# Semaphores for the DMA loads and stores of the first Mamba phase, with the context loads counted per buffer

A Trainium2 kernel in raw Bass, reviewed for correctness before it was run.

## The reference

~~~python
import numpy as np
import jax
import jax.numpy as jnp
def _softmax(x, axis=-1):
    return jax.nn.softmax(x, axis=axis)
def _gelu(x):
    return jax.nn.gelu(x, approximate=True)
def _silu(x):
    return jax.nn.silu(x)
def _sigmoid(x):
    return jax.nn.sigmoid(x)
def _layernorm(x, axis=-1, eps=1e-05):
    m = jnp.mean(x, axis=axis, keepdims=True)
    v = jnp.var(x, axis=axis, keepdims=True)
    return (x - m) / jnp.sqrt(v + eps)
def _scatter_add(tgt, idx, src, axis=0):
    return tgt.at[idx].add(src)
def _segment_sum(src, seg, n):
    return jax.ops.segment_sum(src, seg, n)
kernel_name = 'mk_flamingo_gated_d1_seqx_r2_793fd1'
def setup_inputs(seed: int=0):
    np.random.seed(seed)
    _w = jnp.asarray
    def _rec_inputs():
        import jax
        import jax.numpy as jnp
        _rk = jax.random.key(seed)
        x = 4.136e-05 + 0.9999 * jax.random.normal(jax.random.fold_in(_rk, 1), (4, 1024, 1024), jnp.float32)
        _lenS = 1024 - jax.random.randint(jax.random.fold_in(_rk, 7), (4,), 0, max(1, 1024 // 4) + 1, jnp.int32)
        _lenS2 = 1024 - jax.random.randint(jax.random.fold_in(_rk, 8), (4,), 0, max(1, 1024 // 4) + 1, jnp.int32)
        _ctx_1024P = jax.random.normal(jax.random.fold_in(_rk, 11), (4, 16, 512), jnp.float32)
        _ctx_1024c = jax.random.dirichlet(jax.random.fold_in(_rk, 511), 0.3 * jnp.ones((16,), jnp.float32), (4, 1024))
        _ctx_1024t = jnp.einsum('bsk,bkd->bsd', _ctx_1024c, _ctx_1024P)
        _ctx_1024t = _ctx_1024t * jax.lax.rsqrt(jnp.mean(jnp.square(_ctx_1024t)) + 1e-12) * 0.953939
        ctx_1024 = -0.000292821 + 1.00034 * (_ctx_1024t + 0.3 * jax.random.normal(jax.random.fold_in(_rk, 611), (4, 1024, 512), jnp.float32))
        _g = jax.random.normal(jax.random.fold_in(_rk, 9001), (2, 1), jnp.float32)
        _g = jnp.sign(_g) * jnp.maximum(jnp.abs(_g), 1.0) + (_g == 0) * 1.0
        g_xattn = _g[0]
        g_ffn = _g[1]
        return (x, ctx_1024, g_xattn, g_ffn)
    x, ctx_1024, g_xattn, g_ffn = _rec_inputs()
    def _L0_xattn_setup():
        import jax, jax.numpy as jnp
        import numpy as np
        import math
        B, L, DM = (2, 1024, 512)
        DS, DC, EXP = (16, 4, 2)
        DI = EXP * DM
        DR = math.ceil(DM / 16)
        DT_MIN, DT_MAX, DT_FLOOR = (0.001, 0.1, 0.0001)
        def _ssm_forward(hidden_states, z, in_proj_w, conv_w, conv_b, x_proj_w, dt_proj_w, dt_proj_b, A_log, D):
            b = hidden_states.shape[0]
            x = jnp.einsum('ed,bld->bel', in_proj_w, hidden_states)
            xp = jnp.pad(x, ((0, 0), (0, 0), (DC - 1, 0)))
            xc = jax.lax.conv_general_dilated(xp, conv_w[:, None, :], window_strides=(1,), padding='VALID', dimension_numbers=('NCH', 'OIH', 'NCH'), feature_group_count=DI)
            u = jax.nn.silu(xc + conv_b[None, :, None])
            x_dbl = jnp.einsum('ke,bel->bkl', x_proj_w, u)
            dt_lo = x_dbl[:, :DR]
            Bm = x_dbl[:, DR:DR + DS]
            Cm = x_dbl[:, DR + DS:]
            delta = jax.nn.softplus(jnp.einsum('er,brl->bel', dt_proj_w, dt_lo) + dt_proj_b[None, :, None])
            A = -jnp.exp(A_log)
            def step(state, xs):
                d_t, B_t, C_t, u_t = xs
                dA = jnp.exp(d_t[..., None] * A)
                state = state * dA + (d_t * u_t)[..., None] * B_t[:, None, :]
                y_t = jnp.einsum('ben,bn->be', state, C_t)
                return (state, y_t)
            xs = (jnp.moveaxis(delta, -1, 0), jnp.moveaxis(Bm, -1, 0), jnp.moveaxis(Cm, -1, 0), jnp.moveaxis(u, -1, 0))
            state0 = jnp.zeros((b, DI, DS), delta.dtype)
            _, ys = jax.lax.scan(step, state0, xs)
            y = jnp.moveaxis(ys, 0, -1)
            y = y + D[None, :, None] * u
            y = y * jax.nn.silu(z)
            return jnp.swapaxes(y, 1, 2)
        key = jax.random.key(seed)
        ks = jax.random.split(key, 8)
        hidden_states = jax.random.normal(ks[0], (B, L, DM), jnp.float32)
        z = jax.random.normal(ks[1], (B, DI, L), jnp.float32)
        in_proj_w = jax.random.normal(ks[2], (DI, DM), jnp.float32) * DM ** (-0.5)
        conv_w = jax.random.normal(ks[3], (DI, DC), jnp.float32) * DC ** (-0.5)
        conv_b = jnp.zeros((DI,), jnp.float32)
        x_proj_w = jax.random.normal(ks[4], (DR + 2 * DS, DI), jnp.float32) * DI ** (-0.5)
        dt_std = DR ** (-0.5)
        dt_proj_w = jax.random.uniform(ks[5], (DI, DR), jnp.float32, -dt_std, dt_std)
        dt = jnp.exp(jax.random.uniform(ks[6], (DI,), jnp.float32) * (math.log(DT_MAX) - math.log(DT_MIN)) + math.log(DT_MIN))
        dt = jnp.clip(dt, DT_FLOOR)
        dt_proj_b = dt + jnp.log(-jnp.expm1(-dt))
        A_log = jnp.log(jnp.broadcast_to(jnp.arange(1, DS + 1, dtype=jnp.float32), (DI, DS)))
        D = jnp.ones((DI,), jnp.float32)
        return dict(hidden_states=hidden_states, z=z, in_proj_w=in_proj_w, conv_w=conv_w, conv_b=conv_b, x_proj_w=x_proj_w, dt_proj_w=dt_proj_w, dt_proj_b=dt_proj_b, A_log=A_log, D=D)
    _L0_xattn_all = _L0_xattn_setup()
    _L0_xattn_in = {k: v for k, v in _L0_xattn_all.items() if k in ('in_proj_w', 'conv_w', 'conv_b', 'x_proj_w', 'dt_proj_w', 'dt_proj_b', 'A_log', 'D')}
    del _L0_xattn_all
    def _L0_ffn_setup():
        import jax, jax.numpy as jnp
        import numpy as np
        E = 32
        K = 4
        G = 4
        TG = 2
        H = 1024
        F = 512
        FS = 1024
        SCALE = 2.0
        B, S = (2, 512)
        N = B * S
        CAP = 2 * (N * K // E)
        def _gate(x, gate_w, gate_bias):
            logits = x @ gate_w.T
            scores = jax.nn.sigmoid(logits)
            sc = scores + gate_bias
            n = x.shape[0]
            grp = sc.reshape(n, G, E // G)
            group_scores = jax.lax.top_k(grp, 2)[0].sum(-1)
            _, gidx = jax.lax.top_k(group_scores, TG)
            gmask = jnp.zeros((n, G), sc.dtype).at[jnp.arange(n)[:, None], gidx].set(1.0)
            smask = jnp.repeat(gmask, E // G, axis=1)
            tmp = jnp.where(smask > 0, sc, 0.0)
            _, topk_idx = jax.lax.top_k(tmp, K)
            topk_w = jnp.take_along_axis(scores, topk_idx, axis=1)
            topk_w = topk_w / (topk_w.sum(-1, keepdims=True) + 1e-20)
            return (topk_idx, topk_w * SCALE)
        def _moe(x, topk_idx, topk_w, w1, w2, w3):
            n = x.shape[0]
            flat_e = topk_idx.reshape(-1)
            oh = jax.nn.one_hot(flat_e, E, dtype=jnp.int32)
            pos = (jnp.cumsum(oh, axis=0) * oh).sum(-1) - 1
            keep = pos < CAP
            slot = jnp.where(keep, pos, CAP)
            x_rep = jnp.repeat(x, K, axis=0)
            buf = jnp.zeros((E, CAP, H), x.dtype).at[flat_e, slot].set(x_rep, mode='drop')
            h = jax.nn.silu(jnp.einsum('ech,ehf->ecf', buf, w1)) * jnp.einsum('ech,ehf->ecf', buf, w3)
            ob = jnp.einsum('ecf,efh->ech', h, w2)
            y = ob[flat_e, jnp.minimum(slot, CAP - 1)]
            y = jnp.where(keep[:, None], y, 0.0)
            return (y.reshape(n, K, H) * topk_w[:, :, None]).sum(1)
        key = jax.random.key(seed)
        ks = jax.random.split(key, 9)
        w = 0.02
        return {'hidden_states': jax.random.normal(ks[0], (B, S, H), jnp.float32), 'gate_w': jax.random.normal(ks[1], (E, H), jnp.float32) * w, 'gate_bias': jax.random.normal(ks[2], (E,), jnp.float32) * w, 'w1': jax.random.normal(ks[3], (E, H, F), jnp.float32) * w, 'w2': jax.random.normal(ks[4], (E, F, H), jnp.float32) * w, 'w3': jax.random.normal(ks[5], (E, H, F), jnp.float32) * w, 'shared_gate': jax.random.normal(ks[6], (H, FS), jnp.float32) * w, 'shared_up': jax.random.normal(ks[7], (H, FS), jnp.float32) * w, 'shared_down': jax.random.normal(ks[8], (FS, H), jnp.float32) * w}
    _L0_ffn_all = _L0_ffn_setup()
    _L0_ffn_in = {k: v for k, v in _L0_ffn_all.items() if k in ('gate_w', 'gate_bias', 'w1', 'w2', 'w3', 'shared_gate', 'shared_up', 'shared_down')}
    del _L0_ffn_all
    return {'x': x, 'ctx_1024': ctx_1024, 'g_xattn': g_xattn, 'g_ffn': g_ffn, 'L0_xattn_in_proj_w': _L0_xattn_in['in_proj_w'], 'L0_xattn_conv_w': _L0_xattn_in['conv_w'], 'L0_xattn_conv_b': _L0_xattn_in['conv_b'], 'L0_xattn_x_proj_w': _L0_xattn_in['x_proj_w'], 'L0_xattn_dt_proj_w': _L0_xattn_in['dt_proj_w'], 'L0_xattn_dt_proj_b': _L0_xattn_in['dt_proj_b'], 'L0_xattn_A_log': _L0_xattn_in['A_log'], 'L0_xattn_D': _L0_xattn_in['D'], 'L0_ffn_gate_w': _L0_ffn_in['gate_w'], 'L0_ffn_gate_bias': _L0_ffn_in['gate_bias'], 'L0_ffn_w1': _L0_ffn_in['w1'], 'L0_ffn_w2': _L0_ffn_in['w2'], 'L0_ffn_w3': _L0_ffn_in['w3'], 'L0_ffn_shared_gate': _L0_ffn_in['shared_gate'], 'L0_ffn_shared_up': _L0_ffn_in['shared_up'], 'L0_ffn_shared_down': _L0_ffn_in['shared_down']}
def reference(x, ctx_1024, g_xattn, g_ffn, L0_xattn_in_proj_w, L0_xattn_conv_w, L0_xattn_conv_b, L0_xattn_x_proj_w, L0_xattn_dt_proj_w, L0_xattn_dt_proj_b, L0_xattn_A_log, L0_xattn_D, L0_ffn_gate_w, L0_ffn_gate_bias, L0_ffn_w1, L0_ffn_w2, L0_ffn_w3, L0_ffn_shared_gate, L0_ffn_shared_up, L0_ffn_shared_down):
    import jax
    import jax.numpy as jnp
    def _L0_xattn_ref(hidden_states, z, in_proj_w, conv_w, conv_b, x_proj_w, dt_proj_w, dt_proj_b, A_log, D):
        import jax, jax.numpy as jnp
        import numpy as np
        import math
        B, L, DM = (2, 1024, 512)
        DS, DC, EXP = (16, 4, 2)
        DI = EXP * DM
        DR = math.ceil(DM / 16)
        DT_MIN, DT_MAX, DT_FLOOR = (0.001, 0.1, 0.0001)
        def _ssm_forward(hidden_states, z, in_proj_w, conv_w, conv_b, x_proj_w, dt_proj_w, dt_proj_b, A_log, D):
            b = hidden_states.shape[0]
            x = jnp.einsum('ed,bld->bel', in_proj_w, hidden_states)
            xp = jnp.pad(x, ((0, 0), (0, 0), (DC - 1, 0)))
            xc = jax.lax.conv_general_dilated(xp, conv_w[:, None, :], window_strides=(1,), padding='VALID', dimension_numbers=('NCH', 'OIH', 'NCH'), feature_group_count=DI)
            u = jax.nn.silu(xc + conv_b[None, :, None])
            x_dbl = jnp.einsum('ke,bel->bkl', x_proj_w, u)
            dt_lo = x_dbl[:, :DR]
            Bm = x_dbl[:, DR:DR + DS]
            Cm = x_dbl[:, DR + DS:]
            delta = jax.nn.softplus(jnp.einsum('er,brl->bel', dt_proj_w, dt_lo) + dt_proj_b[None, :, None])
            A = -jnp.exp(A_log)
            def step(state, xs):
                d_t, B_t, C_t, u_t = xs
                dA = jnp.exp(d_t[..., None] * A)
                state = state * dA + (d_t * u_t)[..., None] * B_t[:, None, :]
                y_t = jnp.einsum('ben,bn->be', state, C_t)
                return (state, y_t)
            xs = (jnp.moveaxis(delta, -1, 0), jnp.moveaxis(Bm, -1, 0), jnp.moveaxis(Cm, -1, 0), jnp.moveaxis(u, -1, 0))
            state0 = jnp.zeros((b, DI, DS), delta.dtype)
            _, ys = jax.lax.scan(step, state0, xs)
            y = jnp.moveaxis(ys, 0, -1)
            y = y + D[None, :, None] * u
            y = y * jax.nn.silu(z)
            return jnp.swapaxes(y, 1, 2)
        return _ssm_forward(hidden_states, z, in_proj_w, conv_w, conv_b, x_proj_w, dt_proj_w, dt_proj_b, A_log, D)
    def _L0_ffn_ref(hidden_states, gate_w, gate_bias, w1, w2, w3, shared_gate, shared_up, shared_down):
        import jax, jax.numpy as jnp
        import numpy as np
        E = 32
        K = 4
        G = 4
        TG = 2
        H = 1024
        F = 512
        FS = 1024
        SCALE = 2.0
        B, S = (2, 512)
        N = B * S
        CAP = 2 * (N * K // E)
        def _gate(x, gate_w, gate_bias):
            logits = x @ gate_w.T
            scores = jax.nn.sigmoid(logits)
            sc = scores + gate_bias
            n = x.shape[0]
            grp = sc.reshape(n, G, E // G)
            group_scores = jax.lax.top_k(grp, 2)[0].sum(-1)
            _, gidx = jax.lax.top_k(group_scores, TG)
            gmask = jnp.zeros((n, G), sc.dtype).at[jnp.arange(n)[:, None], gidx].set(1.0)
            smask = jnp.repeat(gmask, E // G, axis=1)
            tmp = jnp.where(smask > 0, sc, 0.0)
            _, topk_idx = jax.lax.top_k(tmp, K)
            topk_w = jnp.take_along_axis(scores, topk_idx, axis=1)
            topk_w = topk_w / (topk_w.sum(-1, keepdims=True) + 1e-20)
            return (topk_idx, topk_w * SCALE)
        def _moe(x, topk_idx, topk_w, w1, w2, w3):
            n = x.shape[0]
            flat_e = topk_idx.reshape(-1)
            oh = jax.nn.one_hot(flat_e, E, dtype=jnp.int32)
            pos = (jnp.cumsum(oh, axis=0) * oh).sum(-1) - 1
            keep = pos < CAP
            slot = jnp.where(keep, pos, CAP)
            x_rep = jnp.repeat(x, K, axis=0)
            buf = jnp.zeros((E, CAP, H), x.dtype).at[flat_e, slot].set(x_rep, mode='drop')
            h = jax.nn.silu(jnp.einsum('ech,ehf->ecf', buf, w1)) * jnp.einsum('ech,ehf->ecf', buf, w3)
            ob = jnp.einsum('ecf,efh->ech', h, w2)
            y = ob[flat_e, jnp.minimum(slot, CAP - 1)]
            y = jnp.where(keep[:, None], y, 0.0)
            return (y.reshape(n, K, H) * topk_w[:, :, None]).sum(1)
        b, s, h = hidden_states.shape
        x = hidden_states.reshape(-1, h)
        topk_idx, topk_w = _gate(x, gate_w, gate_bias)
        out = _moe(x, topk_idx, topk_w, w1, w2, w3)
        shared = jax.nn.silu(x @ shared_gate) * (x @ shared_up) @ shared_down
        return (out + shared).reshape(b, s, h)
    x = x + jnp.tanh(g_xattn[0]) * _L0_xattn_ref(ctx_1024, _layernorm(x, axis=-1), L0_xattn_in_proj_w, L0_xattn_conv_w, L0_xattn_conv_b, L0_xattn_x_proj_w, L0_xattn_dt_proj_w, L0_xattn_dt_proj_b, L0_xattn_A_log, L0_xattn_D)
    x = x + jnp.tanh(g_ffn[0]) * _L0_ffn_ref(_layernorm(x, axis=-1), L0_ffn_gate_w, L0_ffn_gate_bias, L0_ffn_w1, L0_ffn_w2, L0_ffn_w3, L0_ffn_shared_gate, L0_ffn_shared_up, L0_ffn_shared_down)
    return x
_drawn_inputs = setup_inputs
def setup_inputs(seed=0):
    import zlib
    import numpy as np
    out = dict(_drawn_inputs(seed))
    spreads = {'L0_xattn_conv_b': (0.0, 0.1), 'L0_xattn_D': (1.0, 0.2)}
    factors = {'L0_xattn_dt_proj_w': 4.68}
    for name, (base, spread) in spreads.items():
        noise = np.random.default_rng([zlib.crc32(name.encode()), seed]).standard_normal(out[name].shape)
        drawn = base * np.exp(spread * noise) if base else spread * noise
        out[name] = jnp.asarray(drawn.astype(out[name].dtype))
    for name, factor in factors.items():
        out[name] = (out[name] * factor).astype(out[name].dtype)
    return out
~~~

## The kernel before

This version failed with a semaphore race:

~~~text
SemaphoreRace: PE (I-582) waits for semaphore $103 p1_ctx_loaded >= 16, which can be met by SP (I-64) (incremented it to 16) and also by SP (I-70) (incremented it to 32): on hardware the wait may pass after either.
~~~

Parts that the change does not touch are left out, as marked.

~~~python
from contextlib import ExitStack
import concourse.bass as bass
from concourse import mybir
P = 128
B, L, DM = 4, 1024, 512
DI, NST, DR, DC = 1024, 16, 32, 4
H, F, FS = 1024, 512, 1024
NE, TOPK, NG, TG = 32, 4, 4, 2
CAP = 2 * (2 * 512 * TOPK // NE)
NT = B * L
SCALE, EPS = 2.0, 1e-5
ET = DI // P
KD = DM // P
KH = H // P
TT = NT // P
ST = NE * CAP // P
TPE = CAP // P
HB = 512
NEWTON = 3
ROOT = 3 + 3 * NEWTON
CHOICE = 21
ROUTE = CHOICE + 5
DROPPED = 1 << 16
TB = 32
NC = L // TB
GN = 4
NH = NST // 2
BAND = 8
ROW = NC * NH
SKEW = 2 * BAND * ROW + ROW
ALU = mybir.AluOpType
ACT = mybir.ActivationFunctionType
F32 = mybir.dt.float32
F32R = mybir.dt.float32r
I32 = mybir.dt.int32
U32 = mybir.dt.uint32
AX = mybir.AxisListType.X
def after(eng, sem, value):
    if isinstance(value, int):
        if value > 0:
            eng.wait_ge(sem, value)
    else:
        assert value.min_val > 0
        eng.wait_ge(sem, value)
def turns(eng, n, body, last=False, first=1):
    for i in range(first):
        body(i)
    with eng.Fori(first, n - last) as i:
        body(i)
    if last:
        body(n - 1)
class Semaphores(list):
    def __init__(self, nc, ctx):
        self.nc = nc
        ctx.callback(self.give_back)
    def give_back(self):
        self.nc.clear_and_free_semaphores(self)
        self.nc.all_engine_barrier()
    def __call__(self, name):
        self.append(self.nc.alloc_semaphore(name))
        return self[-1]
class Steps:
    def __init__(self, eng, sem, per):
        self.eng, self.sem, self.per, self.n, self.turn = eng, sem, per, 0, 0
    def start(self, turn):
        self.turn, self.n = turn, 0
    def resume(self, turn, n):
        self.turn, self.n = turn, n
    def end(self):
        assert self.n == self.per, (self.n, self.per)
    def then(self, ins, gate=None):
        ins.then_inc(self.sem, 1)
        self.n += 1
        self.eng.wait_ge(self.sem, self.turn * self.per + self.n)
        if gate is not None:
            self.eng.sem_inc(gate, 1)
def inverse_root(st, dve, y, var, tmp):
    st.then(dve.tensor_scalar(tmp[:, 0:1], var, EPS, None, ALU.add))
    st.then(dve.tensor_scalar(tmp[:, 1:2].bitcast(I32), tmp[:, 0:1].bitcast(I32), 1, None, ALU.arith_shift_right))
    st.then(dve.tensor_scalar(y.bitcast(I32), tmp[:, 1:2].bitcast(I32), -1.0, float(0x5F3759DF), ALU.mult, ALU.add))
    for _ in range(NEWTON):
        st.then(dve.scalar_tensor_tensor(out=tmp[:, 1:2], in0=y, scalar=y, in1=tmp[:, 0:1], op0=ALU.mult, op1=ALU.mult))
        st.then(dve.tensor_scalar(tmp[:, 1:2], tmp[:, 1:2], -0.5, 1.5, ALU.mult, ALU.add))
        st.then(dve.tensor_tensor(y, y, tmp[:, 1:2], ALU.mult))
def inverse_roots(st, dve, y, var, tmp):
    st.then(dve.tensor_scalar(tmp[:, 0, :], var, EPS, None, ALU.add))
    st.then(dve.tensor_scalar(tmp[:, 1, :].bitcast(I32), tmp[:, 0, :].bitcast(I32), 1, None, ALU.arith_shift_right))
    st.then(dve.tensor_scalar(y.bitcast(I32), tmp[:, 1, :].bitcast(I32), -1.0, float(0x5F3759DF), ALU.mult, ALU.add))
    for _ in range(NEWTON):
        st.then(dve.tensor_tensor(tmp[:, 1, :], y, y, ALU.mult))
        st.then(dve.tensor_tensor(tmp[:, 1, :], tmp[:, 1, :], tmp[:, 0, :], ALU.mult))
        st.then(dve.tensor_scalar(tmp[:, 1, :], tmp[:, 1, :], -0.5, 1.5, ALU.mult, ALU.add))
        st.then(dve.tensor_tensor(y, y, tmp[:, 1, :], ALU.mult))
def mamba_inputs(nc, io, dr):
    with ExitStack() as ctx:
        sb = lambda name, shape, dt=F32: ctx.enter_context(nc.sbuf_tensor(name, shape, dt))
        sem = Semaphores(nc, ctx)
        Q, SR, ZG, ZR = B * ET, 4, 2, 4
        USILU, XP, DT, LOG, DUT = 1, 1, ET + 2, ET + 4, ET + 6
        def z_steps(g):
            if g < ET:
                a = 1 + 3 * (g // 2) + g % 2
                return (a, a), (a + 1, a + 1)
            a = 13 + (g - ET) * 5 // 2
            return (a, a + 1), (a + 2, a + 3)
        counted = {ZG * g + i: (z_steps(g)[0][i], z_steps(g)[1][i]) for g in range(Q // ZG) for i in range(ZG)}
        z_counted = [[k for k in range(Q) if counted[k][0] == s] for s in range(Q + DUT + 1)]
        z_gated = [[k for k in range(Q) if counted[k][1] == s] for s in range(Q + DUT + 1)]
        w_in = sb("w_in", [P, KD, DI])
        w_x = sb("w_x", [P, ET, DR + 2 * NST])
        w_dts = sb("w_dt_split", [P, DI], F32R)
        conv_w = sb("conv_w", [P, ET, DC])
        conv_b = sb("conv_b", [P, ET])
        dt_b = sb("dt_b", [P, ET])
        a_neg = sb("a_neg", [P, ET, NST + 1])
        ident = sb("ident1", [P, P])
        ctxT = sb("ctxT", [P, 2, KD, L])
        u = sb("u", [P, 2, ET, L])
        xd = sb("xd", [DR + 2 * NST, L])
        xds = sb("xd_split", [P, L], F32R)
        ebuf = sb("ebuf", [P, SR, L])
        rbuf = sb("rbuf", [P, SR, L])
        lbuf = sb("lbuf", [P, SR, L])
        cbuf = sb("cbuf", [P, L])
        w_dt = cbuf[:, 0:DI]
        xz = sb("xz", [P, ZR, L])
        duT = sb("duT", [P, 2, ET, P], F32R)
        bT = sb("bT", [P, 2, 2, ET, NH], F32R)
        bF = sb("bF", [P, ET, NST])
        zero = sb("zero1", [P, ROW])
        stats = sb("stats", [P, 12])
        mv = sb("mv", [P, 2, ZG, 2])
        rstd = sb("rstd", [P, 2, 2, ZG])
        root = sb("root", [P, 2, ZG])
        psX = [ctx.enter_context(nc.psum_tensor(f"psX{i}", [P, L], F32)) for i in range(2)]
        psV = ctx.enter_context(nc.psum_tensor("psV", [P, L], F32))
        psW = ctx.enter_context(nc.psum_tensor("psD", [P, L], F32))
        psD = psW[0:DR + 2 * NST]
        vT = psV[:].rearrange("p (t c) -> p t c", c=P)
        s_w = sem("p1_weights")
        s_first = sem("p1_first_operands")
        s_w2 = sem("p1_in_proj_rest")
        s_ctx = sem("p1_ctx_loaded")
        s_psx = sem("p1_in_projected")
        s_cv = sem("p1_conv_steps")
        s_conv = sem("p1_conv_done")
        s_u = sem("p1_u_ready")
        s_xp = sem("p1_xproj_done")
        s_xd = sem("p1_xd_ready")
        s_xdhi = sem("p1_xd_heads")
        s_xdlo = sem("p1_xd_rests")
        s_wdhi = sem("p1_dt_weight_heads")
        s_wdlo = sem("p1_dt_weight_rests")
        s_cst = sem("p1_c_stored")
        s_dt = sem("p1_step_sizes")
        s_abs = sem("p1_abs_done")
        s_exp = sem("p1_exp_done")
        s_ln = sem("p1_ln_done")
        s_cs = sem("p1_correction_steps")
        s_cor = sem("p1_correction")
        s_lc = sem("p1_log1p")
        s_dl = sem("p1_delta")
        s_du = sem("p1_du")
        s_dutr = sem("p1_du_transposed")
        s_duhi = sem("p1_du_heads")
        s_dulo = sem("p1_du_rests")
        s_dust = [sem(f"p1_du_stored{i}") for i in range(2)]
        s_st = [sem(f"p1_delta_stored{i}") for i in range(SR)]
        s_ust = [sem(f"p1_u_stored{i}") for i in range(2 * ET)]
        s_bn = sem("p1_bn_stats")
        s_fence = sem("p1_dve_gate")
        s_mv = sem("p1_mean_and_variance")
        s_rt = sem("p1_root_steps")
        s_z = sem("p1_z_scales")
        s_xz = [sem(f"p1_x_loaded{i}") for i in range(ZR)]
        s_sz = sem("p1_gate")
        s_sztr = sem("p1_gate_transposed")
        s_szev = sem("p1_gate_copied")
        s_szst = [sem(f"p1_gate_stored{i}") for i in range(ZR)]
        s_bttr = sem("p1_b_transposed")
        s_bf = sem("p1_b_copied")
        s_bthi = sem("p1_b_heads")
        s_btlo = sem("p1_b_rests")
        s_btst = sem("p1_b_stored")
        s_btz = sem("p1_b_bands_zero")
        s_zero = sem("p1_zero")
        s_a = sem("p1_a")
        s_a2 = sem("p1_a2")
        s_ast = sem("p1_a_stored")
        block = ctx.enter_context(nc.Block())
        f32 = lambda ap: ap.bitcast(F32)
        def steps(body):
            for s in range(Q + DUT + 1):
                body(s)
        def on_tile(s, lag, do):
            if 0 <= s - lag < Q:
                do(s - lag)
        def batch_at(s, et):
            return s // ET - 1 if s % ET == et and 0 < s // ET <= B else None
        def u_at(q, start=0, size=L):
            return u[:, (q // ET) % 2, q % ET, start:start + size]
        def times_u(eng, q):
            eng.wait_ge(s_dl, q + 1)
            eng.tensor_tensor(ebuf[:, q % SR, :], rbuf[:, q % SR, :], u_at(q), ALU.mult).then_inc(s_du, 1)
        tail = lambda q: q >= Q - LOG
        drain = lambda s: s >= Q
        def du_bank(q):
            bank = psX[q % 2] if drain(q + DUT) else psV
            return bank[:].rearrange("p (t c) -> p t c", c=P)
        @block.sync
        def _(sp):
            w_src = io["w_in"].rearrange("(k p) e -> p k e", p=P)
            ctx_src = io["ctxT"].rearrange("b (k p) l -> b p k l", p=P)
            sp.dma_start(w_in[:, :, 0:HB], w_src[:, :, 0:HB]).then_inc(s_first, 16)
            sp.dma_start(ctxT[:, 0, :, 0:HB], ctx_src[0][:, :, 0:HB]).then_inc(s_first, 16)
            for dst, src in ((w_x[:], io["w_x"].rearrange("(t p) k -> p t k", p=P)),
                             *((w_dt[k * DR:(k + 1) * DR], io["w_dt"]) for k in range(P // DR)),
                             (conv_w[:], io["conv_w"].rearrange("(t p) k -> p t k", p=P)),
                             (conv_b[:], io["conv_b"]), (dt_b[:], io["dt_b"]),
                             (a_neg[:], io["a_log_d"].rearrange("(t p) k -> p t k", p=P)), (ident[:], io["ident"])):
                sp.dma_start(dst, src).then_inc(s_w, 16)
            sp.dma_start(ctxT[:, 0, :, HB:L], ctx_src[0][:, :, HB:L]).then_inc(s_ctx, 16)
            sp.dma_start(w_in[:, :, HB:DI], w_src[:, :, HB:DI]).then_inc(s_w2, 16)
            def x_tile(q):
                return io["x"][q // ET, (q % ET) * P:(q % ET + 1) * P, :]
            def load_x(k):
                after(sp, s_szst[k % ZR], (k // ZR) * 16)
                sp.dma_start(xz[:, k % ZR, :], x_tile(k)).then_inc(s_xz[k % ZR], 16)
            def load_ctx(b):
                after(sp, s_psx, (b - 1) * ET)
                sp.dma_start(ctxT[:, b % 2], ctx_src[b]).then_inc(s_ctx, 16)
            def store_u(q):
                sp.wait_ge(s_u, q + 1)
                sp.dma_start(dr["u"][q], u_at(q)).then_inc(s_ust[q % (2 * ET)], 16)
            def store_c(b):
                sp.wait_ge(s_xd, b + 1)
                sp.dma_start(dr["c"][b], xd[DR + NST:DR + 2 * NST, :]).then_inc(s_cst, 16)
            def store_b(b, part, twin):
                if part == 0 and twin == 0:
                    sp.wait_ge(s_bthi, b + 1)
                    sp.wait_ge(s_btlo, b + 1)
                    sp.wait_ge(s_btz, 16 * (b + 1))
                for k in range(P // TB):
                    band = dr["bT"][b, part]
                    diagonal = bass.AP(band.tensor, band.offset + twin * BAND * ROW + k * ET * NH,
                                       [[SKEW, TB], [TB * SKEW, 2], [1, ET * NH]])
                    sp.dma_start(diagonal, f32(bT[k::P // TB, part]).rearrange("t h j n -> t h (j n)")).then_inc(s_btst, 16)
            def store_delta(q):
                sp.wait_ge(s_dl, q + 1)
                sp.dma_start(dr["dl"][q], rbuf[:, q % SR, :]).then_inc(s_st[q % SR], 16)
            def store_gate(k):
                sp.wait_ge(s_szev, k + 1)
                sp.dma_start(dr["szT"][k].rearrange("p t c -> p (t c)"), xz[:, k % ZR, :]).then_inc(s_szst[k % ZR], 16)
            def store_du(q):
                for part, ready in ((0, s_duhi), (1, s_dulo)):
                    sp.wait_ge(ready, q + 1)
                    sp.dma_start(dr["duT"][q, part].rearrange("t (k j) e -> (t k) j e", j=ET), f32(duT[:, part]))\
                        .then_inc(s_dust[part], 16)
            def clear_b(b):
                sp.wait_ge(s_zero, 1)
                bands = dr["bT"][b].rearrange("c h z -> (c h z)").rearrange("(p r z) -> p r z", p=P, z=ROW)
                sp.dma_start(bands, zero[:].unsqueeze(1).to_broadcast([P, bands.shape[1], ROW])).then_inc(s_btz, 16)
            def step(s):
                on_tile(s, LOG + 1, store_delta)
                for g in range(2, Q // ZG):
                    if z_steps(g)[0][0] - 1 == s:
                        for i in range(ZG):
                            load_x(ZG * g + i)
                if s % ET == 1 and s // ET + 1 < B:
                    load_ctx(s // ET + 1)
                if s % ET == 3 and s // ET < B:
                    clear_b(s // ET)
                on_tile(s, DUT, store_du)
                on_tile(s, XP, store_u)
                b = batch_at(s, 2)
                if b is not None:
                    store_c(b)
                for i in range(4):
                    b = batch_at(s, 4 + i)
                    if b is not None:
                        store_b(b, i // 2, i % 2)
                for k in z_gated[s]:
                    store_gate(k)
            for k in range(2 * ZG):
                load_x(k)
            steps(step)
            sp.wait_ge(s_a2, 1)
            sp.dma_start(dr["a"].rearrange("t p n -> p t n"), a_neg[:]).then_inc(s_ast, 16)
            sp.wait_ge(s_ast, 16)
            sp.wait_ge(s_cst, 16 * B)
            sp.wait_ge(s_btst, 4 * P // TB * 16 * B)
            for s in s_ust:
                sp.wait_ge(s, 16 * B // 2)
            for s in s_st:
                sp.wait_ge(s, 16 * Q // SR)
            for s in s_dust:
                sp.wait_ge(s, 16 * Q)
            for s in s_szst:
                sp.wait_ge(s, 16 * Q // ZR)
        @block.tensor
        def _(pe):
            pe.wait_ge(s_first, 32)
            readers = []
            def take_v(*then):
                for sem_, n in readers:
                    pe.wait_ge(sem_, n)
                readers[:] = then
            def in_proj(q, hb):
                b, et = q // ET, q % ET
                if et == 0 and hb == 0 and b:
                    pe.wait_ge(s_ctx, b * 16 + 16)
                if q == 0 and hb == 1:
                    pe.wait_ge(s_ctx, 16)
                if q == HB // P and hb == 0:
                    pe.wait_ge(s_w2, 16)
                if hb == 0:
                    after(pe, s_conv, q - 1)
                for k in range(KD):
                    mm = pe.matmul(psX[q % 2][:, hb * HB:(hb + 1) * HB], w_in[:, k, et * P:(et + 1) * P],
                                   ctxT[:, b % 2, k, hb * HB:(hb + 1) * HB], start=(k == 0), stop=(k == KD - 1))
                if hb:
                    mm.then_inc(s_psx, 1)
            def dt_proj(q):
                et = q % ET
                if et == 0:
                    pe.wait_ge(s_xdhi, 2 * (q // ET + 1))
                    pe.wait_ge(s_xdlo, 2 * (q // ET + 1))
                if q == 0:
                    pe.wait_ge(s_wdlo, 2)
                take_v((s_abs, q + 1))
                for hb in range(2):
                    mm = pe.matmul(psV[:, hb * HB:(hb + 1) * HB], w_dts[:, et * P:(et + 1) * P],
                                   xds[:, hb * HB:(hb + 1) * HB], start=True, stop=True)
                mm.then_inc(s_dt, 1)
            def x_proj(q):
                pe.wait_ge(s_u, q + 1)
                if q % ET == 0:
                    after(pe, s_xd, q // ET)
                    after(pe, s_xdlo, 2 * (q // ET))
                for hb in range(2):
                    mm = pe.matmul(psD[:, hb * HB:(hb + 1) * HB], w_x[:, q % ET, :], u_at(q, hb * HB, HB),
                                   start=(q % ET == 0), stop=(q % ET == ET - 1))
                mm.then_inc(s_xp, 1)
            def gate_transpose(k):
                pe.wait_ge(s_sz, k + 1)
                take_v((s_szev, k + 1))
                for t in range(ET):
                    mm = pe.transpose(vT[:, t, :], xz[:, k % ZR, t * P:(t + 1) * P], ident[:])
                mm.then_inc(s_sztr, 1)
            def b_transpose(b):
                pe.wait_ge(s_xd, b + 1)
                take_v((s_bf, b + 1))
                for t in range(ET):
                    mm = pe.transpose(vT[:, t, 0:NST], xd[DR:DR + NST, t::ET], ident[DR:DR + NST, DR:DR + NST])
                mm.then_inc(s_bttr, 1)
            def du_transpose(q):
                pe.wait_ge(s_du, q + 1)
                if not drain(q + DUT):
                    take_v((s_dulo, q + 1))
                else:
                    pe.wait_ge(s_conv, Q - 1 + q % 2)
                    if drain(q + DUT - 2):
                        pe.wait_ge(s_dulo, q - 1)
                for t in range(ET):
                    mm = pe.transpose(du_bank(q)[:, t, :], ebuf[:, q % SR, t::ET], ident[:])
                mm.then_inc(s_dutr, 1)
            def step(s):
                if s == 1:
                    pe.wait_ge(s_w, 16 * 10)
                if drain(s):
                    on_tile(s, DT, dt_proj)
                    on_tile(s, DUT, du_transpose)
                else:
                    on_tile(s, DUT, du_transpose)
                    on_tile(s, 0, lambda q: in_proj(q, 0))
                    on_tile(s, DT, dt_proj)
                    if s < DT:
                        for k in z_gated[s][:1]:
                            gate_transpose(k)
                    on_tile(s, 0, lambda q: in_proj(q, 1))
                if s >= DT:
                    for k in z_gated[s][:1]:
                        gate_transpose(k)
                on_tile(s, XP, x_proj)
                for k in z_gated[s][1:]:
                    gate_transpose(k)
                b = batch_at(s, 2)
                if b is not None:
                    b_transpose(b)
            steps(step)
        @block.scalar
        def _(act):
            act.wait_ge(s_w, 16 * 10)
            act.activation(w_dts[:], w_dt, ACT.Copy).then_inc(s_wdhi, 1)
            act.activation(a_neg[:, :, 0:NST], a_neg[:, :, 0:NST], ACT.Exp).then_inc(s_a, 1)
            def low_rank(b):
                act.wait_ge(s_xp, b * ET + ET)
                after(act, s_cst, b * 16)
                after(act, s_bttr, b)
                after(act, s_dt, b * ET)
                for k in range(2):
                    act.activation(xds[k * DR:(k + 1) * DR, :], psD[0:DR, :], ACT.Copy).then_inc(s_xdhi, 1)
                act.activation(xd[:, :], psD, ACT.Copy).then_inc(s_xd, 1)
            def b_head(b):
                act.wait_ge(s_bttr, b + 1)
                after(act, s_btlo, b)
                act.activation(bF[:], vT[:, :, 0:NST], ACT.Copy).then_inc(s_bf, 1)
                act.wait_ge(s_bf, b + 1)
                after(act, s_btst, b * 4 * P // TB * 16)
                act.activation(bT[:, 0], bF[:].rearrange("p j (h n) -> p h j n", n=NH), ACT.Copy).then_inc(s_bthi, 1)
            def u_silu(q):
                act.wait_ge(s_conv, q + 1)
                act.activation(u_at(q), u_at(q), ACT.Silu).then_inc(s_u, 1)
            def z_silu(k):
                i, par = k % ZG, (k // ZG) % 2
                act.wait_ge(s_z, k // ZG + 1)
                act.activation(xz[:, k % ZR, :], xz[:, k % ZR, :], ACT.Silu, bias=rstd[:, par, 1, i:i + 1],
                               scale=rstd[:, par, 0, i:i + 1]).then_inc(s_sz, 1)
            def gate_copy(k):
                act.wait_ge(s_sztr, k + 1)
                act.activation(xz[:, k % ZR, :], psV[:, :], ACT.Copy).then_inc(s_szev, 1)
            def du_head(q):
                act.wait_ge(s_dutr, q + 1)
                after(act, s_dust[0], q * 16)
                after(act, s_dulo, q)
                act.activation(duT[:, 0], du_bank(q), ACT.Copy).then_inc(s_duhi, 1)
            def softplus(q):
                et = q % ET
                act.wait_ge(s_dt, q + 1)
                after(act, s_st[q % SR], (q // SR) * 16)
                after(act, s_dutr, q - SR + 1)
                act.activation(rbuf[:, q % SR, :], psV[:, :], ACT.Relu, bias=dt_b[:, et:et + 1])
                act.activation(ebuf[:, q % SR, :], psV[:, :], ACT.Abs, bias=dt_b[:, et:et + 1]).then_inc(s_abs, 1)
            def exp_pair(q):
                if q % 2:
                    act.preload_act_table_set("natural_log_exp_and_others")
                    act.wait_ge(s_abs, q + 1)
                    for e in (q - 1, q):
                        act.activation(ebuf[:, e % SR, :], ebuf[:, e % SR, :], ACT.Exp, scale=-1.0).then_inc(s_exp, 1)
            def log_pair(q):
                if q % 2:
                    act.wait_ge(s_exp, q + 1)
                    after(act, s_dl, q - SR + 1)
                    for e in (q - 1, q):
                        act.activation(lbuf[:, e % SR, :], ebuf[:, e % SR, :], ACT.Ln, bias=1.0).then_inc(s_ln, 1)
            def step(s):
                b = batch_at(s, 1)
                if b is not None:
                    low_rank(b)
                if drain(s):
                    on_tile(s, DT + 1, log_pair)
                    on_tile(s, USILU, u_silu)
                    on_tile(s, DT, softplus)
                    on_tile(s, DUT, du_head)
                else:
                    on_tile(s, DUT, du_head)
                    on_tile(s, DT + 1, log_pair)
                    if s < DT:
                        for k in z_gated[s]:
                            z_silu(k)
                        for k in z_gated[s][:1]:
                            gate_copy(k)
                    on_tile(s, USILU, u_silu)
                if s >= DT:
                    for k in z_gated[s]:
                        z_silu(k)
                if not drain(s):
                    on_tile(s, DT, softplus)
                on_tile(s, DT, exp_pair)
                for k in z_gated[s][0 if s >= DT else 1:]:
                    gate_copy(k)
                b = batch_at(s, 2)
                if b is not None:
                    b_head(b)
            steps(step)
        @block.vector
        def _(dve):
            dve.memset(zero[:], 0.0).then_inc(s_zero, 1)
            cv = Steps(dve, s_cv, DC - 1)
            cs = Steps(dve, s_cs, 1)
            rt = Steps(dve, s_rt, 3 + 4 * NEWTON)
            def gate_stats(k):
                i, par = k % ZG, (k // ZG) % 2
                dve.wait_ge(s_xz[k % ZR], (k // ZR) * 16 + 16)
                after(dve, s_mv, k)
                dve.bn_stats(stats[:, 0:6], xz[:, k % ZR, 0:HB])
                dve.bn_stats(stats[:, 6:12], xz[:, k % ZR, HB:L]).then_inc(s_bn, 1)
                dve.wait_ge(s_bn, k + 1)
                dve.sem_inc(s_fence, 1)
                after(dve, s_z, k // ZG - 1)
                dve.bn_aggr(mv[:, par, i, :], stats[:, :]).then_inc(s_mv, 1)
            def gate_scales(g):
                rt.start(g)
                dve.wait_ge(s_mv, g * ZG + ZG)
                after(dve, s_sz, (g - 1) * ZG)
                inverse_roots(rt, dve, rstd[:, g % 2, 0, :], mv[:, g % 2, :, 1], root)
                rt.end()
                dve.scalar_tensor_tensor(out=rstd[:, g % 2, 1, :], in0=mv[:, g % 2, :, 0], scalar=-1.0,
                                         in1=rstd[:, g % 2, 0, :], op0=ALU.mult, op1=ALU.mult).then_inc(s_z, 1)
            def convolve(q):
                et, px = q % ET, psX[q % 2]
                dve.wait_ge(s_psx, q + 1)
                after(dve, s_ust[q % (2 * ET)], (q // (2 * ET)) * 16)
                after(dve, s_du, q - 2 * ET + 1)
                cv.start(q)
                cv.then(dve.tensor_scalar(u_at(q), px[:, :], conv_w[:, et, DC - 1:DC], conv_b[:, et:et + 1],
                                          ALU.mult, ALU.add))
                for k in range(1, DC):
                    ins = dve.scalar_tensor_tensor(out=u_at(q, k, L - k), in0=px[:, 0:L - k],
                                                   scalar=conv_w[:, et, DC - 1 - k:DC - k], in1=u_at(q, k, L - k),
                                                   op0=ALU.mult, op1=ALU.add)
                    if k < DC - 1:
                        cv.then(ins)
# ... lines 514 to 582 left out
def selective_scan(nc, io, dr):
    with ExitStack() as ctx:
        sb = lambda name, shape, dt=F32: ctx.enter_context(nc.sbuf_tensor(name, shape, dt))
        sem = Semaphores(nc, ctx)
        NU = B * ET
        SETS = NU * NST
        PARTS = 4
        CP = NC // PARTS
        HR = 4
        AHEAD, BEHIND = 3, 6
        GATED, SKIPPED = 1, 6
# ... lines 594 to 604 left out
        da = [ctx.enter_context(nc.psum_tensor(f"da{i}", [P, L], F32)) for i in range(2)]
        psb = ctx.enter_context(nc.psum_tensor("psb", [P, CP, TB, GN], F32))
        psy = ctx.enter_context(nc.psum_tensor("psy", [P, ET, P], F32))
# ... lines 608 to 799 left out
def shared_pass(nc, io, dr, part, slots, weights, out=None):
    route = part == 0
    with ExitStack() as ctx:
        nm = lambda name: f"{name}_s{part}"
        sb = lambda name, shape, dt=F32: ctx.enter_context(nc.sbuf_tensor(nm(name), shape, dt))
        ps = lambda name, shape: ctx.enter_context(nc.psum_tensor(nm(name), shape, F32))
        named = Semaphores(nc, ctx)
        sem = lambda name: named(nm(name))
        EG = NE // NG
        KF = HB // P
        WN = KH * HB
# ... lines 811 to 851 left out
        SUMS = TOPK + 1
        halves = (slice(0, WN // 2), slice(WN // 2, WN))
        NCONST = 8 if route else 2
# ... lines 855 to 1270 left out
def experts(nc, io, dr):
    with ExitStack() as ctx:
        sb = lambda name, shape, dt=F32: ctx.enter_context(nc.sbuf_tensor(name, shape, dt))
        ps = lambda name, shape: ctx.enter_context(nc.psum_tensor(name, shape, F32))
        sem = Semaphores(nc, ctx)
        KF = F // P
        WN = KH * F
        IR, WR, XT = 4, 4, 4
# ... lines 1279 to 1311 left out
        ROUNDS = [("h", 0, 0), ("x", 0, 0), ("h", 1, 0), ("x", 0, 1), ("x", 1, 0), ("x", 1, 1)]
        H_DONE = (1, 3)
        X_DONE = (4, 6)
        halves = (slice(0, WN // 2), slice(WN // 2, WN))
        NR = len(ROUNDS)
        HEAD = 2 * TPE
# ... lines 1318 to 1545 left out
def program(nc, io, out):
    assert FS == 2 * HB
    dt = lambda name, shape, t=F32: nc.dram_tensor(name, shape, t, kind="Internal").ap()
# ... lines 1549 to 1557 left out
    with (nc.sbuf_tensor("slots", [P, TT * TOPK], I32) as slots, nc.sbuf_tensor("weights", [P, TT * TOPK], F32) as weights):
# ... lines 1559 to 1561 left out
def kernel(x, ctx_1024, g_xattn, g_ffn, L0_xattn_in_proj_w, L0_xattn_conv_w, L0_xattn_conv_b, L0_xattn_x_proj_w,
# ... lines 1563 to 1569 left out
    arrays = dict(
        x=np.asarray(x), ctxT=np.ascontiguousarray(np.asarray(ctx_1024).transpose(0, 2, 1)),
        w_in=t(L0_xattn_in_proj_w), w_x=t(L0_xattn_x_proj_w), w_dt=t(L0_xattn_dt_proj_w),
        conv_w=np.asarray(L0_xattn_conv_w), conv_b=per_tile(L0_xattn_conv_b), dt_b=per_tile(L0_xattn_dt_proj_b),
# ... lines 1574 to 1580 left out
    io = {k: nc.dram_tensor("in_" + k, a.shape, mybir.dt.from_np(a.dtype), kind="ExternalInput").ap()
          for k, a in arrays.items()}
    out = nc.dram_tensor("out", (B, L, H), F32, kind="ExternalOutput").ap()
# ... lines 1584 to 1587 left out
~~~

## The change

The context tensor is double-buffered in `ctxT`, and its loads used to share one completion semaphore although two of them can be in flight together. The new version gives each of the two buffers its own semaphore, indexed by `b % 2`. PE then waits on the count that belongs to the buffer it is about to read, so a load into one half cannot satisfy a wait meant for the other. The early start on the first half-columns of batch 0 is kept.

~~~diff
--- before.py
+++ after.py
@@ -139,9 +139,9 @@
         vT = psV[:].rearrange("p (t c) -> p t c", c=P)
         s_w = sem("p1_weights")
         s_first = sem("p1_first_operands")
         s_w2 = sem("p1_in_proj_rest")
-        s_ctx = sem("p1_ctx_loaded")
+        s_ctx = [sem(f"p1_ctx_loaded{i}") for i in range(2)]
         s_psx = sem("p1_in_projected")
         s_cv = sem("p1_conv_steps")
         s_conv = sem("p1_conv_done")
         s_u = sem("p1_u_ready")
@@ -218,18 +218,18 @@
                              (conv_w[:], io["conv_w"].rearrange("(t p) k -> p t k", p=P)),
                              (conv_b[:], io["conv_b"]), (dt_b[:], io["dt_b"]),
                              (a_neg[:], io["a_log_d"].rearrange("(t p) k -> p t k", p=P)), (ident[:], io["ident"])):
                 sp.dma_start(dst, src).then_inc(s_w, 16)
-            sp.dma_start(ctxT[:, 0, :, HB:L], ctx_src[0][:, :, HB:L]).then_inc(s_ctx, 16)
+            sp.dma_start(ctxT[:, 0, :, HB:L], ctx_src[0][:, :, HB:L]).then_inc(s_ctx[0], 16)
             sp.dma_start(w_in[:, :, HB:DI], w_src[:, :, HB:DI]).then_inc(s_w2, 16)
             def x_tile(q):
                 return io["x"][q // ET, (q % ET) * P:(q % ET + 1) * P, :]
             def load_x(k):
                 after(sp, s_szst[k % ZR], (k // ZR) * 16)
                 sp.dma_start(xz[:, k % ZR, :], x_tile(k)).then_inc(s_xz[k % ZR], 16)
             def load_ctx(b):
                 after(sp, s_psx, (b - 1) * ET)
-                sp.dma_start(ctxT[:, b % 2], ctx_src[b]).then_inc(s_ctx, 16)
+                sp.dma_start(ctxT[:, b % 2], ctx_src[b]).then_inc(s_ctx[b % 2], 16)
             def store_u(q):
                 sp.wait_ge(s_u, q + 1)
                 sp.dma_start(dr["u"][q], u_at(q)).then_inc(s_ust[q % (2 * ET)], 16)
             def store_c(b):
@@ -307,11 +307,11 @@
                 readers[:] = then
             def in_proj(q, hb):
                 b, et = q // ET, q % ET
                 if et == 0 and hb == 0 and b:
-                    pe.wait_ge(s_ctx, b * 16 + 16)
+                    pe.wait_ge(s_ctx[b % 2], (b // 2) * 16 + 16)
                 if q == 0 and hb == 1:
-                    pe.wait_ge(s_ctx, 16)
+                    pe.wait_ge(s_ctx[0], 16)
                 if q == HB // P and hb == 0:
                     pe.wait_ge(s_w2, 16)
                 if hb == 0:
                     after(pe, s_conv, q - 1)
~~~

## The check

The check is the build for the chip, then a run in the instruction-level simulator with its race detector on. The run must end, and the outputs must be finite and agree with the reference within bounds. The ways it can end:

A. it passes
B. a data race: two accesses to the same memory (SBUF, PSUM or DRAM) that nothing orders, a PSUM bank conflict among them
C. a semaphore race: a wait that different increments can meet, or an increment or clear that is not ordered with a wait and can change what the wait sees
D. deadlock or hang: instructions wait on each other for ever, whether the build finds the cycle, the simulator stops, or the run times out
E. NaN or inf turns up in an output or on the way
F. wrong values: finite, but they differ from the reference by more than the check allows
G. a read of memory that was never written or still holds another tile's data, or an access out of bounds
H. the build refuses the kernel: no space, an operand or instruction that the hardware rules do not allow, or a check of the builder such as low-precision accumulation
I. the chip stops the program with an error

## The review, before the run

**The changed semaphores.** `s_ctx[0]` is raised by the tail load of batch 0 (to 16) and by `load_ctx(2)` (to 32). `s_ctx[1]` is raised by `load_ctx(1)` (16) and `load_ctx(3)` (32). PE waits for 16 on `s_ctx[0]` at q=0, hb=1. It then waits `(b // 2) * 16 + 16`, which is 16 on `[1]` for b=1, 32 on `[0]` for b=2 and 32 on `[1]` for b=3. The counts match.

**Ordering of those increments.** `load_ctx(2)` first waits `s_psx >= 8`. That count comes from the last matmul of q=7, which PE issues after its wait for `s_ctx[0] >= 16`. `load_ctx(3)` waits `s_psx >= 16`, behind PE's b=1 wait at q=8. No later increment can therefore meet an earlier wait. The same `s_psx` waits protect the reuse of each `ctxT` half. The reported race is closed.

**Other start-up semaphores.** `s_first` has two DMAs and a wait of 32. `s_w` has 1+4+5 = 10 DMAs and a wait of 160. `s_w2` has one. Each wait needs the full sum, so all are safe.

**Slot semaphores.** `s_xz`, `s_szst`, `s_st`, `s_ust` and `s_dust` have one semaphore per slot or part. The visible reuse waits on the previous transfer before the next is issued. `s_cst` is shared, but `low_rank(b)` waits `b * 16` before raising `s_xd`, and `store_c(b)` waits on `s_xd`. `s_btst` receives 256 per batch. `b_head(b)` waits for the whole sum before `s_bthi` lets the next stores out.

**`s_btz`, the doubtful place.** `clear_b(b)` waits only for `s_zero` and raises the one shared `s_btz` by 16. It runs at s = 3, 11, 19, 27 (`if s % ET == 3`). The wait is in `store_b(b, 0, 0)`: `sp.wait_ge(s_btz, 16 * (b + 1))`, reached through `batch_at(s, 4)` at s = 12, 20, 28, 36.

- At s=12, SP waits for 16, but it already issued `clear_b(1)` at s=11.
- At s=20 it waits for 32 with `clear_b(2)` already issued; s=28 is the same with `clear_b(3)`.

Between `clear_b(0)` and `clear_b(1)` SP waits on `s_psx`, `s_u`, `s_xd`, `s_szev` and `s_szst`. None of these is a wait on `s_btz` itself. Both DMAs leave on the SP queue, which does not order completions. The earlier tool message treated two SP DMAs (I-64, I-70) as alternatives for one wait of 16.

The Trainium skill's page "DMA: Bandwidth & Descriptors" gives the mechanism. Each of up to 16 SDMA engines adds its own +1, so two DMAs in flight on one semaphore can together reach the first threshold before the first has landed. The diagonal stores of batch 0 could then be overwritten by late zeros in `dr["bT"][0]`. This is the fault just repaired for `s_ctx`, on another semaphore. It comes later in time, which explains why the previous run stopped before it. An omitted wait on `s_btz` elsewhere that gates SP would save it, but the visible code shows no need for one.

**Deadlock.** Loads at `z_steps(g)[0][0] - 1` follow the stores of g-2 for all g (g=10 loads at 17, g=8 is stored at 15 and 16). In the drain, `softplus(22)` needs `du_transpose(18)`, which PE reaches at the same step without needing that softplus. No cycle found.

**Space.** Phase 1 uses 76 semaphores from about $100, below 256. PSUM uses 4+2+2 = 8 banks.

**Numerics and shapes.** The change alters no operand, address or dtype. Later phases and part of the vector code are not visible.

The place that deserves the least trust is the `s_btz` wait in `store_b`.

Chances: A 0.23, B 0.05, C 0.64, D 0.02, E 0.01, F 0.02, G 0.01, H 0.01, I 0.01.

Forecast: C

## The result

The version deadlocked.

~~~text
DeadlockException: Deadlock detected!
simulate(): machine quiescent with 31 timeline(s) still parked — deadlock:
  core 0 I-1042: parked on DeviceAcquire { device: Engine { engine: PE, component: WAIT_STAGE }, role: OTHER, parts: DeviceParts { mask: 65535, mode: 0 } }
  core 0 I-1042: parked on SemWait { wait: SyncWait { sync_type: semaphore, id: 127, ant_name: Some("p1_du_rests"), wait_mode: sem_ge_imm, wait_value: Some(4), wait_reg: None }, receive_overhead_ns: 29 }
  core 0 I-1043: parked on DeviceAcquire { device: Engine { engine: PE, component: WAIT_STAGE }, role: OTHER, parts: DeviceParts { mask: 65535, mode: 0 } }
  core 0 I-1044: parked on DeviceAcquire { device: Engine { engine: PE, component: WAIT_STAGE }, role: OTHER, parts: DeviceParts { mask: 65535, mode: 0 } }
  core 0 I-1045: parked on DeviceAcquire { device: Engine { engine: PE, component: WAIT_STAGE }, role: OTHER, parts: DeviceParts { mask: 65535, mode: 0 } }
  core 0 I-1046: parked on DeviceAcquire { device: Engine { engine: PE, component: WAIT_STAGE }, role: OTHER, parts: DeviceParts { mask: 65535, mode: 0 } }
  core 0 I-1047: parked on DeviceAcquire { device: Engine { engine: PE, component: WAIT_STAGE }, role: OTHER, parts: DeviceParts { mask: 65535, mode: 0 } }
  core 0 I-1049: parked on DeviceAcquire { device: Engine { engine: PE, component: WAIT_STAGE }, role: OTHER, parts: DeviceParts { mask: 65535, mode: 0 } }
  core 0 I-1947: parked on SemWait { wait: SyncWait { sync_type: semaphore, id: 116, ant_name: Some("p1_step_sizes"), wait_mode: sem_ge_imm, wait_value: Some(8), wait_reg: None }, receive_overhead_ns: 8 }
  core 0 I-1948: parked on DeviceAcquire { device: Engine { engine: Activation, component: WAIT_STAGE }, role: OTHER, parts: DeviceParts { mask: 65535, mode: 0 } }
  core 0 I-1949: parked on DeviceAcquire { device: Engine { engine: Activation, component: WAIT_STAGE }, role: OTHER, parts: DeviceParts { mask: 65535, mode: 0 } }
  core 0 I-1952: parked on DeviceAcquire { device: Engine { engine: Activation, component: WAIT_STAGE }, role: OTHER, parts: DeviceParts { mask: 65535, mode: 0 } }
  core 0 I-227: parked on SemWait { wait: SyncWait { sync_type: semaphore, id: 126, ant_name: Some("p1_du_heads"), wait_mode: sem_ge_imm, wait_value: Some(4), wait_reg: None }, receive_overhead_ns: 0 }
  core 0 I-3088: parked on SemWait { wait: SyncWait { sync_type: semaphore, id: 126, ant_name: Some("p1_du_heads"), wait_mode: sem_ge_imm, wait_value: Some(4), wait_reg: None }, receive_overhead_ns: 11 }
[cut]
~~~

## The repair

A later version passed the same check. Against the failing version:

~~~diff
--- before.py
+++ after.py
@@ -90,19 +90,19 @@
         st.then(dve.tensor_tensor(tmp[:, 1, :], y, y, ALU.mult))
         st.then(dve.tensor_tensor(tmp[:, 1, :], tmp[:, 1, :], tmp[:, 0, :], ALU.mult))
         st.then(dve.tensor_scalar(tmp[:, 1, :], tmp[:, 1, :], -0.5, 1.5, ALU.mult, ALU.add))
         st.then(dve.tensor_tensor(y, y, tmp[:, 1, :], ALU.mult))
 def mamba_inputs(nc, io, dr):
     with ExitStack() as ctx:
         sb = lambda name, shape, dt=F32: ctx.enter_context(nc.sbuf_tensor(name, shape, dt))
         sem = Semaphores(nc, ctx)
         Q, SR, ZG, ZR = B * ET, 4, 2, 4
-        USILU, XP, DT, LOG, DUT = 1, 1, ET + 2, ET + 4, ET + 6
+        USILU, XP, DT, LOG, DUT = 1, 1, ET + 1, ET + 3, ET + 5
         def z_steps(g):
             if g < ET:
                 a = 1 + 3 * (g // 2) + g % 2
                 return (a, a), (a + 1, a + 1)
             a = 13 + (g - ET) * 5 // 2
             return (a, a + 1), (a + 2, a + 3)
         counted = {ZG * g + i: (z_steps(g)[0][i], z_steps(g)[1][i]) for g in range(Q // ZG) for i in range(ZG)}
         z_counted = [[k for k in range(Q) if counted[k][0] == s] for s in range(Q + DUT + 1)]
         z_gated = [[k for k in range(Q) if counted[k][1] == s] for s in range(Q + DUT + 1)]
~~~

## Why

The two waits that close the cycle lie outside the changed lines. `low_rank` on ACT contains `after(act, s_dt, b * ET)`, and `dt_proj` on PE begins with `take_v((s_abs, q + 1))`. With `DT = ET + 2 = 10` and `DUT = ET + 6 = 14`, both land in step 17 (`Q = 32`, so this is not a drain step).

Code order on PE in step 17:

1. `du_transpose(3)` (17 − 14). Its `take_v((s_dulo, q + 1))` leaves the reader `(s_dulo, 4)` for the next user of `psV`.
2. `in_proj(17, 0)`.
3. `dt_proj(7)` (17 − 10). Its `take_v` waits for `s_dulo >= 4`. Only its last matmul raises `s_dt` to 8.

Code order on ACT in step 17:

1. `low_rank(1)`, since `batch_at(17, 1)` is 1. It waits for `s_dt >= 8`.
2. `du_head(3)`, which raises `s_duhi` to 4.

So PE in `dt_proj(7)` waits for `s_dulo >= 4`. That increment is made in lines left out above. By its name, and by the second wait on `p1_du_heads` in the message, it follows `s_duhi >= 4`. The holder of `s_duhi` is `du_head(3)`, which stands behind `low_rank(1)` on ACT. `low_rank(1)` waits for `s_dt >= 8`, and the holder of that is `dt_proj(7)`. The cycle is closed.

The message agrees. PE is parked on `p1_du_rests` at 4, and ACT work is parked on `p1_step_sizes` at 8. `softplus(7)` waits for that same 8, but it comes after `du_head(3)` in the step. Had ACT got that far, `p1_du_heads` would not still be awaited at 4, so the parked wait is the one in `low_rank(1)`. The visible wait for `s_duhi` at 4 is `store_du(3)` on SP, also step 17.

Batch 0 escapes because `after` skips a value of 0.

The `s_ctx` change has no part in this. All these lines were there before it. The earlier run ended on a race at PE I-582, while PE is now stuck at I-1042, so the race most likely hid the deadlock.

The repair is the single line of lags. With `DT = ET + 1`, `dt_proj(7)` moves to step 16, and with `DUT = ET + 5`, `du_transpose(3)` and `du_head(3)` move there too. ACT now issues `du_head(3)` a whole step before `low_rank(1)`. `dt_proj(7)` can then finish, and `s_dt` reaches 8.

This is a cure. The wait in `low_rank` stays, and the order it states is needed: `low_rank(1)` overwrites `xds`, which `dt_proj(0..7)` reads.

`DUT` has to move with `DT`. `softplus(4)` waits for `s_dutr >= 1`. With 9 and 14, `du_transpose(0)` would come at PE step 14, after `dt_proj(4)` at step 13. It would then need `s_abs >= 5`, directly or through an earlier `take_v`, from that same `softplus(4)`. That is a new cycle by the code (not run).

`LOG` keeps its distance to the other two. In the visible code it sets only `store_delta` and `tail`, and whether it had to move is not settled.

The evidence also does not settle why the shared `s_btz` draws no objection. The repaired version passes with it untouched.

## On a chip

The fault would hang a chip too: PE and ACT each wait on a semaphore that only a later instruction of the other can lead to, whatever the timing. This rests on the code, on the inferred source of `s_dulo`, and on the Trainium skill's page "Debugging Trainium Hangs", which lists an unsatisfiable set of semaphore waits as a cause of hangs.

## The review in hindsight

The review chose C and gave D 0.02. The step that went wrong is the conclusion "No cycle found." The sentence before it, on `softplus(22)` and `du_transpose(18)`, holds by the code. The review tested one drain step and the gate loads, and took the steady steps as sound. It did read `low_rank(b)`, but only for its `s_cst` wait; the neighbouring `after(act, s_dt, b * ET)` was not traced.

Writing out step 17 for PE and ACT would have shown the fault. `low_rank(1)` needs `dt_proj(7)`, which runs in step 17 after `du_transpose(3)` and inherits its `(s_dulo, 4)` reader, while `du_head(3)` stands behind `low_rank(1)`. Of the links in this cycle only the one from `s_duhi` to the `s_dulo` increment is out of sight, and the name "p1_du_rests" after "p1_du_heads" suggests its source.

The case for `s_btz` did not hold for this check. In the failing run `store_du(3)` in step 17 was already waiting (most likely I-227, whose number lies between SP's I-70 and PE's I-582), so SP had passed the `s_btz` wait of step 12. The repaired version keeps the same `s_btz` lines and passes. The reading of the changed `s_ctx` counts was right.

## What to carry to other kernels

When a fix removes an early failure, trace the rest of the program afresh, because the old run may not have reached it. In a software pipeline over several engines, write out one steady step per engine in code order, above all the step where once-per-batch work falls in, and follow each wait to the instruction that satisfies it. Include waits carried over in lists such as `readers`: they tie an instruction to the consumer of whatever last used the buffer.
